# A change to a kernel

A Trainium2 kernel in Tile for eight cores. Each change is traced through the code before it is run; then its result is given, and at the end why.

## The inputs

From the reference program:

~~~python
kernel_name = 'mk_prb_d1_jaxref_r4_728603'
~~~

The reference program's inputs, by name, type and shape, before any split over the cores:

~~~text
L0_attn_x: bfloat16 [16, 1024, 256]
L0_attn_log_A: bfloat16 [256, 32]
L0_attn_B_w: bfloat16 [32, 256]
L0_attn_B_b: bfloat16 [32]
L0_attn_C_w: bfloat16 [32, 256]
L0_attn_C_b: bfloat16 [32]
L0_attn_D_skip: bfloat16 [256]
L0_attn_dt_w: bfloat16 [256, 256]
L0_attn_dt_b: bfloat16 [256]
L0_ffn_wg: bfloat16 [256, 8]
L0_ffn_w1: bfloat16 [8, 256, 1024]
L0_ffn_b1: bfloat16 [8, 1024]
L0_ffn_w2: bfloat16 [8, 1024, 256]
L0_ffn_b2: bfloat16 [8, 256]
~~~

## The kernel

This version passes the check below.

~~~python
import numpy as np
import concourse.bass as bass
import concourse.tile as tile
from concourse import mybir
from concourse.kernels.custom_comms.mesh import tile_mesh_allgather_device
BF = mybir.dt.bfloat16
F32 = mybir.dt.float32
I32 = mybir.dt.int32
U32 = mybir.dt.uint32
ACTF = mybir.ActivationFunctionType
OP = mybir.AluOpType
AX = mybir.AxisListType
NCORE = 8
S = 1024
D = 256
NST = 32
E = 8
H = 1024
NT = 16
CAP = 4096
NSLOT_T = 39
NG = 4
GN = NST // NG
def input_shard_spec():
    return {"L0_attn_x": (("core_a", "core_b", "hbm"), None, None)}
def kernel(tc: tile.TileContext, ins: dict, outs: list) -> None:
    nc = tc.nc
    x = ins["L0_attn_x"]
    out = outs[0]
    groups = [list(range(NCORE))]
    sel_d = nc.inline_tensor(
        np.kron(np.eye(4, dtype=np.float32), np.ones((1, 128), np.float32)), name="c_sel"
    )
    iota8_d = nc.inline_tensor(np.arange(8, dtype=np.float32)[None, :], name="c_iota8")
    iotaj_d = nc.inline_tensor(
        np.repeat(np.arange(40, dtype=np.float32), 8)[None, :], name="c_iotaj"
    )
    before_d = nc.inline_tensor(np.tril(np.ones((8, 8), np.float32), -1), name="c_before")
    from contextlib import ExitStack
    with ExitStack() as stk:
        cst = stk.enter_context(tc.tile_pool(name="cst", bufs=1))
        big = stk.enter_context(tc.tile_pool(name="big", bufs=1))
        tmp = stk.enter_context(tc.tile_pool(name="tmp", bufs=2))
        rep = stk.enter_context(tc.tile_pool(name="rep", bufs=GN + 2))
        lop = stk.enter_context(tc.tile_pool(name="lop", bufs=3))
        ysp = stk.enter_context(tc.tile_pool(name="ysp", bufs=2 * NG + 1))
        ffp = stk.enter_context(tc.tile_pool(name="ffp", bufs=2))
        dr = stk.enter_context(tc.tile_pool(name="dr", bufs=1, space=bass.MemoryType.DRAM))
        psU = stk.enter_context(tc.psum_pool(name="psU", bufs=2))
        psY = stk.enter_context(tc.psum_pool(name="psY", bufs=1))
        psM = stk.enter_context(tc.psum_pool(name="psM", bufs=2))
        def mtile(shape, dt=F32):
            return psM.tile(shape, dt, name="m", tag="m")
        nc.scalar.preload_act_table_set("natural_log_exp_and_others")
        x_sb = big.tile([128, NT, D], BF, name="x_sb", tag="x_sb")
        def load_x(eng, s, q):
            lo = s * 8 + q * 4
            eng.dma_start(
                out=x_sb[:, lo : lo + 4, :],
                in_=x[s, q * 512 : (q + 1) * 512, :].rearrange("(i p) d -> p i d", p=128),
            )
        load_x(nc.sync, 0, 0)
        dtw = tmp.tile([128, 2, D], BF, name="dtw", bufs=1)
        nc.scalar.dma_start(out=dtw[:], in_=ins["L0_attn_dt_w"][:, :].rearrange("(k p) d -> p k d", p=128))
        load_x(nc.scalar, 0, 1)
        bcw = tmp.tile([64, D], BF, name="bcw", bufs=1)
        nc.scalar.dma_start(out=bcw[0:32, :], in_=ins["L0_attn_B_w"][:, :])
        nc.scalar.dma_start(out=bcw[32:64, :], in_=ins["L0_attn_C_w"][:, :])
        dtb = cst.tile([128, 2], BF, name="dtb")
        nc.sync.dma_start(out=dtb[:], in_=ins["L0_attn_dt_b"][:].rearrange("(k p) -> p k", p=128))
        logA = tmp.tile([128, 2, NST], BF, name="logA", bufs=1)
        nc.sync.dma_start(out=logA[:], in_=ins["L0_attn_log_A"][:, :].rearrange("(k p) n -> p k n", p=128))
        bb = cst.tile([128, NST], BF, name="bb")
        nc.sync.dma_start(
            out=bb[:],
            in_=ins["L0_attn_B_b"][:].rearrange("(o n) -> o n", o=1).partition_broadcast(128).rearrange("p o n -> p (o n)"),
        )
        cb = cst.tile([32, 1], BF, name="cb")
        nc.sync.dma_start(out=cb[:], in_=ins["L0_attn_C_b"][:].rearrange("(p o) -> p o", o=1))
        load_x(nc.sync, 1, 0)
        load_x(nc.sync, 1, 1)
        wg = cst.tile([128, 2, E], BF, name="wg")
        nc.sync.dma_start(out=wg[:], in_=ins["L0_ffn_wg"][:, :].rearrange("(k p) e -> p k e", p=128))
        dsk = cst.tile([128, 2], BF, name="dsk")
        nc.sync.dma_start(out=dsk[:], in_=ins["L0_attn_D_skip"][:].rearrange("(k p) -> p k", p=128))
        iota8 = cst.tile([128, 8], F32, name="iota8")
        nc.sync.dma_start(out=iota8[:], in_=iota8_d[0:1, :].partition_broadcast(128).rearrange("p o e -> p (o e)"))
        iotaj = cst.tile([1, 40, 8], BF, name="iotaj")
        nc.gpsimd.memset(iotaj[:], 0.0)
        pid = nc.sync.partition_id()
        before = cst.tile([128, 8], F32, name="before")
        nc.sync.dma_start(
            out=before[:],
            in_=before_d[bass.ds(pid, 1), :].partition_broadcast(128).rearrange("p o e -> p (o e)"),
        )
        ones = cst.tile([128, 128], BF, name="ones")
        nc.gpsimd.memset(ones[:], 1.0)
        ident = cst.tile([128, 128], BF, name="ident")
        nc.gpsimd.affine_select(
            out=ident[:], in_=ones[:], pattern=[[1, 128]], compare_op=OP.is_equal, fill=0.0, base=0, channel_multiplier=-1
        )
        upper = cst.tile([128, 128], BF, name="upper")
        nc.gpsimd.affine_select(
            out=upper[:], in_=ones[:], pattern=[[1, 128]], compare_op=OP.is_gt, fill=0.0, base=0, channel_multiplier=-1
        )
        sel = cst.tile([128, 512], BF, name="sel")
        nc.gpsimd.memset(sel[:], 0.0)
        nc.gpsimd.dma_start(out=sel[0:4, :], in_=sel_d[:, :])
        nc.gpsimd.dma_start(out=iotaj[:], in_=iotaj_d[0:1, :].rearrange("o (j e) -> o j e", e=8))
        negA = cst.tile([128, 2, NST], F32, name="negA")
        dtb_f = cst.tile([128, 2], F32, name="dtb_f")
        nc.gpsimd.tensor_copy(dtb_f[:], dtb[:])
        cb_f = cst.tile([32, 1], F32, name="cb_f")
        dsk_f = cst.tile([128, 2], F32, name="dsk_f")
        diagD = cst.tile([128, 2, 128], BF, name="diagD")
        def late_consts():
            nc.gpsimd.tensor_copy(cb_f[:], cb[:])
            nc.gpsimd.tensor_scalar(negA[:], negA[:], -1.0, None, OP.mult)
            nc.gpsimd.tensor_copy(dsk_f[:], dsk[:])
            for k in range(2):
                nc.gpsimd.tensor_scalar(diagD[:, k, :], ident[:], dsk_f[:, k : k + 1], None, OP.mult)
        eps = cst.tile([128, 1], F32, name="eps")
        nc.vector.memset(eps[:], 1e-5)
        wT = cst.tile([128, 2, D], BF, name="wT")
        bcT = cst.tile([128, 2, 64], BF, name="bcT")
        pt = mtile([128, 2, D], BF)
        for k in range(2):
            for m in range(2):
                nc.tensor.transpose(pt[:, k, m * 128 : (m + 1) * 128], dtw[:, m, k * 128 : (k + 1) * 128], ident[:])
        nc.scalar.copy(wT[:], pt[:])
        pt = mtile([128, 2, 64], BF)
        for k in range(2):
            nc.tensor.transpose(pt[:, k, :], bcw[:, k * 128 : (k + 1) * 128], ident[0:64, 0:64])
        nc.scalar.copy(bcT[:], pt[:])
        mv = cst.tile([128, NT, 2], F32, name="mv")
        rstd = cst.tile([128, NT], F32, name="rstd")
        xn = big.tile([128, NT, D], BF, name="xn", tag="xn")
        xnT = big.tile([128, 2, NT * 128], BF, name="xnT")
        def stats(lo, hi):
            sts = []
            for i in range(lo, hi):
                st = tmp.tile([128, nc.vector.BN_STATS_DIM], F32, name="bnst", bufs=8)
                nc.vector.bn_stats(st[:], x_sb[:, i, :])
                sts.append(st)
            for i in range(lo, hi):
                nc.vector.bn_aggr(mv[:, i, :], sts[i - lo][:])
            lv = tmp.tile([128, 8], F32, name="lv")
            nc.scalar.activation(lv[:, 0 : hi - lo], mv[:, lo:hi, 1], ACTF.Ln, bias=eps[:])
            nc.scalar.activation(rstd[:, lo:hi], lv[:, 0 : hi - lo], ACTF.Exp, scale=-0.5)
        def normalise(lo, hi):
            for i in range(lo, hi):
                nc.vector.tensor_scalar(
                    xn[:, i, :], x_sb[:, i, :], mv[:, i, 0:1], rstd[:, i : i + 1], OP.subtract, OP.mult
                )
        def flip(dst, src, lo):
            p = mtile([128, 2, 512], BF)
            for k in range(2):
                for j in range(4):
                    nc.tensor.transpose(
                        p[:, k, j * 128 : (j + 1) * 128], src[:, lo + j, k * 128 : (k + 1) * 128], ident[:]
                    )
            nc.scalar.copy(dst[:, :, lo * 128 : (lo + 4) * 128], p[:])
        todo = {}
        def at(i, fn, *args):
            todo.setdefault(i, []).append((fn, args))
        dt = big.tile([128, 2, NT * 128], F32, name="dt")
        wTok = big.tile([128, NT, D], BF, name="wTok")
        b_sb = big.tile([128, NT, NST], BF, name="b_sb")
        c_dram = [dr.tile([NST, S], BF, name="c_dram%d" % s) for s in range(2)]
        pbs = {}
        def proj_b(s, nb):
            pb = pbs[s, nb] = mtile([128, 4, NST])
            lo = s * 8 + nb * 4
            for j in range(4):
                for k in range(2):
                    nc.tensor.matmul(
                        pb[:, j, :],
                        lhsT=xnT[:, k, (lo + j) * 128 : (lo + j + 1) * 128],
                        rhs=bcT[:, k, 0:32],
                        start=k == 0,
                        stop=k == 1,
                    )
        def bias_b(s, nb):
            lo = s * 8 + nb * 4
            nc.vector.tensor_tensor(
                b_sb[:, lo : lo + 4, :], pbs.pop((s, nb))[:], bb[:].unsqueeze(1).to_broadcast([128, 4, NST]), OP.add
            )
        def proj_c(s, nb):
            pc = mtile([32, 512])
            for k in range(2):
                nc.tensor.matmul(
                    pc[:],
                    lhsT=bcT[:, k, 32:64],
                    rhs=xnT[:, k, s * 1024 + nb * 512 : s * 1024 + (nb + 1) * 512],
                    start=k == 0,
                    stop=k == 1,
                )
            c_sb = tmp.tile([32, 512], BF, name="c_sb", tag="w")
            if s == 0:
                nc.vector.tensor_scalar(c_sb[:], pc[:], cb_f[:, 0:1], None, OP.add)
            else:
                nc.scalar.activation(c_sb[:], pc[:], ACTF.Identity, bias=cb_f[:, 0:1])
            nc.sync.dma_start(out=c_dram[s][:, nb * 512 : (nb + 1) * 512], in_=c_sb[:])
        def dt_z(s, hf, nb):
            cols = slice(s * 1024 + nb * 512, s * 1024 + (nb + 1) * 512)
            z = mtile([128, 512])
            for k in range(2):
                nc.tensor.matmul(
                    z[:], lhsT=wT[:, k, hf * 128 : (hf + 1) * 128], rhs=xnT[:, k, cols], start=k == 0, stop=k == 1
                )
            a = tmp.tile([128, 512], F32, name="sp_a")
            nc.scalar.activation(a[:], z[:], ACTF.Abs, bias=dtb_f[:, hf : hf + 1])
            return a, z
        def dt_e(hf, a, z):
            r = tmp.tile([128, 512], F32, name="sp_r")
            nc.vector.tensor_scalar(r[:], z[:], dtb_f[:, hf : hf + 1], 0.0, OP.add, OP.max)
            nc.scalar.activation(a[:], a[:], ACTF.Exp, scale=-1.0)
            nc.scalar.activation(a[:], a[:], ACTF.Ln, bias=1.0)
            return a, r
        def dt_w(s, hf, nb, eng, a, r):
            cols = slice(s * 1024 + nb * 512, s * 1024 + (nb + 1) * 512)
            eng.tensor_tensor(dt[:, hf, cols], r[:], a[:], OP.add)
            w = tmp.tile([128, 512], BF, name="w", tag="w")
            eng.tensor_tensor(w[:], dt[:, hf, cols], xnT[:, hf, cols], OP.mult)
            return w
        ZW = {}
        def dt_steps(t, s, hf, nb):
            k = (s, hf, nb)
            V = nc.vector
            def z():
                ZW[k] = dt_z(s, hf, nb)
            def e():
                ZW[k] = dt_e(hf, *ZW[k])
            def w():
                ZW[k] = dt_w(s, hf, nb, V, *ZW[k])
                cost["D"] += 1.9
            at(t, z)
            at(t + 1, e)
            at(t + 3, w)
            at(t + 4, lambda: proj_w(s, hf, nb, ZW.pop(k)))
        def proj_w(s, hf, nb, w):
            p = mtile([128, 4, 128], BF)
            for j in range(4):
                nc.tensor.transpose(p[:, j, :], w[:, j * 128 : (j + 1) * 128], ident[:])
            lo = s * 8 + nb * 4
            nc.scalar.copy(wTok[:, lo : lo + 4, hf * 128 : (hf + 1) * 128], p[:])
        y_parts = {}
        reps = {}
        cost = {"P": 0.0, "D": 0.0}
        def rep_load(s, n):
            nc.sync.dma_start(
                out=reps[s, n][0][:],
                in_=c_dram[s][n : n + 1, :].partition_broadcast(128).rearrange("p o t -> p (o t)"),
            )
        def rep_tiles(s, n, load=True):
            cr = rep.tile([128, 1024], BF, name="cr")
            dg = rep.tile([128, 8, 128], BF, name="dg")
            nc.gpsimd.affine_select(
                out=dg[:],
                in_=b_sb[:, s * 8 : (s + 1) * 8, n : n + 1].to_broadcast([128, 8, 128]),
                pattern=[[0, 8], [1, 128]],
                compare_op=OP.is_equal,
                fill=0.0,
                base=0,
                channel_multiplier=-1,
            )
            cost["P"] += 1.05
            reps[s, n] = cr, dg
            if load:
                rep_load(s, n)
        CUTS = ((0, 512), (512, 896), (896, 1024))
        units = [
            (s, g, hf, g * GN + q, 0, 1024)
            for s in range(2) for g in range(NG) for hf in range(2) for q in range(GN)
        ][: -2 * GN]
        NW = len(units)
        ends = []
        for lo, hi in CUTS:
            units += [(1, NG - 1, hf, (NG - 1) * GN + q, lo, hi) for hf in range(2) for q in range(GN)]
            ends.append(len(units) - 1)
        NU = len(units)
        carry = cst.tile([128, 2 * GN], BF, name="carry")
        def place(i):
            w = units[i][5] - units[i][4]
            per = 1024 // w
            k = 0 if i < NW else (i - NW) % per
            return i - k, per, k * w
        firsts = [i for i in range(NU) if place(i)[0] == i]
        a_at, u_at = {}, {}
        for k, f in enumerate(firsts):
            if k >= 3:
                a_at.setdefault(firsts[k - 3], []).append(f)
            if k >= 2:
                u_at.setdefault(firsts[k - 1] - 1, []).append(f)
        def shared(store, pool, i, dt_, name, bufs):
            f, per, off = place(i)
            if i == f:
                store["buf", name, f] = pool.tile([128, 1024], dt_, name=name, tag=name, bufs=bufs)
            w = units[i][5] - units[i][4]
            return store["buf", name, f][:, off : off + w]
        bufs_ = {}
        keep = {}
        def emit_k(i):
            if i in keep:
                nc.scalar.copy(*keep.pop(i))
        y_last = {}
        ab, uu, hh, hcs, ys_ps = {}, {}, {}, {}, {}
        def emit_a(i):
            if place(i)[0] != i:
                return
            for k in range(i, i + place(i)[1]):
                s, g, hf, n, lo, hi = units[k]
                t = shared(bufs_, lop, k, F32, "abar", 4)
                nc.scalar.activation(
                    t, dt[:, hf, s * 1024 + lo : s * 1024 + hi], ACTF.Exp, scale=negA[:, hf, n : n + 1]
                )
                ab[k] = t
        def emit_u(i):
            if place(i)[0] != i:
                return
            for k in range(i, i + place(i)[1]):
                s, g, hf, n, lo, hi = units[k]
                u = shared(bufs_, psU, k, F32, "u", 2)
                dg = reps[s, n][1]
                for j in range(lo // 128, hi // 128):
                    nc.tensor.matmul(
                        u[:, j * 128 - lo : (j + 1) * 128 - lo],
                        lhsT=wTok[:, s * 8 + j, hf * 128 : (hf + 1) * 128],
                        rhs=dg[:, j, :],
                        start=True,
                        stop=True,
                    )
                uu[k] = u
        def emit_s(i):
            s, g, hf, n, lo, hi = units[i]
            w = hi - lo
            h = shared(bufs_, lop, i, BF, "h", 4)
            c = hf * GN + n % GN
            nc.vector.tensor_tensor_scan(
                h, ab.pop(i), uu.pop(i), 0.0 if lo == 0 else carry[:, c : c + 1], OP.mult, OP.add
            )
            if hi < 1024:
                keep[i] = carry[:, c : c + 1], h[:, w - 1 : w]
            hh[i] = h
            cost["D"] += 0.06 + 2.133 * w / 1024
        def emit_h(i, eng):
            s, g, hf, n, lo, hi = units[i]
            hc = shared(bufs_, lop, i, BF, "hc", 4)
            eng.tensor_tensor(hc, hh.pop(i), reps[s, n][0][:, lo:hi], OP.mult)
            hcs[i] = hc
        def emit_n(i):
            s, g, hf, n, lo, hi = units[i]
            q = n - g * GN
            w = hi - lo
            blocks = [(b, min(b + 512, w)) for b in range(0, w, 512)]
            if q == 0:
                ys_ps[0] = [psY.tile([128, 512], F32, name="y%d" % nb) for nb in range(len(blocks))]
            hc = hcs.pop(i)
            for nb, (b0, b1) in enumerate(blocks):
                nc.tensor.matmul(
                    ys_ps[0][nb][:, 0 : b1 - b0], lhsT=ident[:], rhs=hc[:, b0:b1],
                    start=q == 0, stop=q == GN - 1,
                )
            if q == GN - 1:
                ys = ysp.tile([128, 1024], BF, name="ys")
                for nb, (b0, b1) in enumerate(blocks):
                    nc.scalar.copy(ys[:, b0:b1], ys_ps[0][nb][:, 0 : b1 - b0])
                if w == 1024:
                    y_parts[s, hf, g] = ys
                else:
                    for j in range(lo // 128, hi // 128):
                        y_last[hf, j] = ys[:, j * 128 - lo : (j + 1) * 128 - lo]
        gate = cst.tile([128, NT, 2], F32, name="gate")
        slot = cst.tile([128, NT, 2], I32, name="slot")
        te = cst.tile([1, 40], I32, name="te")
        xd = dr.tile([40 * 128, D], BF, name="xd")
        od = dr.tile([40 * 128, D], BF, name="od")
        R = {}
        sh = [128, NT, E]
        sh4 = [128, NT, 2, E]
        def r_tile(name, shape, dt_=F32, tag=None):
            R[name] = tmp.tile(shape, dt_, name="r_" + name, tag=tag or "r_" + name, bufs=1)
            return R[name]
        def router_0():
            zero = ffp.tile([128, 1024], BF, name="zero", tag="hT", bufs=3)
            nc.gpsimd.memset(zero[:], 0.0)
            nc.sync.dma_start(
                out=xd[:, :].rearrange("(a p b) d -> p a (b d)", p=128, b=4),
                in_=zero[:].unsqueeze(1).to_broadcast([128, 10, 1024]),
            )
            R["xT"] = big.tile([128, 2, NT * 128], BF, name="xT", tag="xT")
        def router_1():
            xT = R["xT"]
            pl = mtile([128, NT + 1, E])
            for j in range(NT):
                for k in range(2):
                    nc.tensor.matmul(
                        pl[:, j, :], lhsT=xT[:, k, j * 128 : (j + 1) * 128], rhs=wg[:, k, :], start=k == 0, stop=k == 1
                    )
            for k in range(2):
                nc.tensor.matmul(pl[:, NT, :], lhsT=ones[:], rhs=wg[:, k, :], start=k == 0, stop=k == 1)
            R["pl"] = pl
        def router_1b():
            pl = R["pl"]
            cs = r_tile("cs", [128, E])
            nc.vector.tensor_copy(cs[:], pl[:, NT, :])
            lg = r_tile("lg", sh)
            t1 = r_tile("t1", sh)
            nc.vector.tensor_tensor(
                t1[:], mv[:, :, 0:1].to_broadcast(sh), cs[:].unsqueeze(1).to_broadcast(sh), OP.mult
            )
            nc.vector.tensor_tensor(lg[:], pl[:, 0:NT, :], t1[:], OP.subtract)
            nc.vector.tensor_tensor(lg[:], lg[:], rstd[:].unsqueeze(2).to_broadcast(sh), OP.mult)
            r_tile("mx", [128, NT, 8])
            r_tile("ix", [128, NT, 8], U32)
            cost["D"] += 0.9
        def router_2(lo):
            for j in range(lo, lo + 8):
                nc.vector.max(R["mx"][:, j, :], R["lg"][:, j, :])
            for j in range(lo, lo + 8):
                nc.vector.max_index(R["ix"][:, j, :], R["mx"][:, j, :], R["lg"][:, j, :])
            cost["D"] += 1.25
        def router_3():
            mx, ix = R["mx"], R["ix"]
            ed = r_tile("ed", [128, NT])
            nc.vector.tensor_tensor(ed[:], mx[:, :, 1], mx[:, :, 0], OP.subtract)
            nc.scalar.activation(ed[:], ed[:], ACTF.Exp)
            ixf = r_tile("ixf", [128, NT, 2])
            nc.vector.tensor_copy(ixf[:], ix[:, :, 0:2])
            mask = r_tile("mask", sh4, BF)
            for k in range(2):
                nc.vector.tensor_tensor(
                    mask[:, :, k, :], iota8[:].unsqueeze(1).to_broadcast(sh),
                    ixf[:, :, k : k + 1].to_broadcast(sh), OP.is_equal,
                )
            pp = mtile([128, 2, NT, 2 * E])
            R["pp"] = pp
            mflat = mask[:].rearrange("p i k e -> p (i k e)")
            nc.tensor.matmul(pp[:, 0, :, :].rearrange("p i c -> p (i c)"), lhsT=upper[:], rhs=mflat, start=True, stop=True)
            nc.tensor.matmul(pp[:, 1, :, :].rearrange("p i c -> p (i c)"), lhsT=ones[:], rhs=mflat, start=True, stop=True)
            tot = r_tile("tot", [128, NT, 2 * E])
            pre = r_tile("pre", sh4)
            nc.scalar.copy(tot[:], pp[:, 1, :, :])
            nc.scalar.copy(pre[:].rearrange("p i k e -> p i (k e)"), pp[:, 0, :, :])
            cost["D"] += 1.0
        def router_4():
            tot, pre, ed = R["tot"], R["pre"], R["ed"]
            den = r_tile("den", [128, NT])
            nc.vector.tensor_scalar(den[:], ed[:], 1.0, None, OP.add)
            nc.vector.reciprocal(den[:], den[:])
            cum = tot
            for lv, stp in enumerate((1, 2, 4, 8)):
                nx = tmp.tile([128, NT, 2 * E], F32, name="cum%d" % (lv % 2), tag="cum%d" % (lv % 2), bufs=1)
                nc.vector.tensor_copy(nx[:, 0:stp, :], cum[:, 0:stp, :])
                nc.vector.tensor_tensor(nx[:, stp:, :], cum[:, stp:, :], cum[:, : NT - stp, :], OP.add)
                cum = nx
            grand = r_tile("grand", [128, 2, E])
            nc.vector.tensor_copy(grand[:], cum[:, NT - 1, :].rearrange("p (k e) -> p k e", k=2))
            pref = pre[:].rearrange("p i k e -> p i (k e)")
            nc.vector.tensor_tensor(pref, pref, cum[:], OP.add)
            nc.vector.tensor_tensor(pref, pref, tot[:], OP.subtract)
            every = r_tile("every", [128, 8, 2 * E])
            tile_mesh_allgather_device(
                tc, every[:], grand[:].rearrange("p k e -> p (k e)"), "R p f -> S p R f", replica_groups=groups
            )
            cost["D"] += 2.3
        def router_5():
            grand, pre, mask = R["grand"], R["pre"], R["mask"]
            ne = r_tile("ne", [128, E])
            nc.vector.tensor_tensor(ne[:], grand[:, 0, :], grand[:, 1, :], OP.add)
            nc.vector.tensor_scalar(ne[:], ne[:], 127.0, None, OP.add)
            nti = r_tile("nti", [128, E], I32)
            nc.vector.tensor_copy(nti[:], ne[:])
            nc.vector.tensor_single_scalar(nti[:], nti[:], 7, OP.arith_shift_right)
            ntf = r_tile("ntf", [128, E])
            nc.vector.tensor_copy(ntf[:], nti[:])
            one8 = r_tile("one8", [128, E])
            nc.vector.memset(one8[:], 1.0)
            inc = r_tile("inc", [128, E])
            nc.vector.tensor_tensor_scan(inc[:], one8[:], ntf[:], 0.0, OP.mult, OP.add)
            off = r_tile("off", [128, 2, E])
            nc.vector.tensor_tensor(off[:, 0, :], inc[:], ntf[:], OP.subtract)
            nc.vector.tensor_scalar(off[:, 0, :], off[:, 0, :], 128.0, None, OP.mult)
            nc.vector.tensor_tensor(off[:, 1, :], off[:, 0, :], grand[:, 0, :], OP.add)
            t2 = tmp.tile(sh4, F32, name="t2", tag="cum0", bufs=1)
            nc.vector.tensor_tensor(t2[:], pre[:], off[:].unsqueeze(1).to_broadcast(sh4), OP.add)
            nc.vector.tensor_tensor(t2[:], t2[:], mask[:], OP.mult)
            slf = r_tile("slf", [128, NT, 2])
            nc.vector.tensor_reduce(slf[:], t2[:], axis=AX.X, op=OP.add)
            nc.vector.tensor_copy(slot[:], slf[:])
            incb = r_tile("incb", [1, E], BF)
            nc.vector.tensor_copy(incb[:], inc[0:1, :])
            tge = r_tile("tge", [1, 40, 8], BF, tag="r_tot")
            nc.vector.tensor_tensor(tge[:], iotaj[:], incb[0:1, :].unsqueeze(1).to_broadcast([1, 40, 8]), OP.is_ge)
            tef = r_tile("tef", [1, 40])
            nc.vector.tensor_reduce(tef[:], tge[:], axis=AX.X, op=OP.add)
            nc.vector.tensor_scalar(tef[:], tef[:], 7.0, None, OP.min)
            nc.vector.tensor_copy(te[:], tef[:])
            cost["D"] += 3.0
        scattered = []
        def scatter(j):
            for k in range(2):
                w = nc.gpsimd.indirect_dma_start(
                    out=xd[:, :],
                    out_offset=bass.IndirectOffsetOnAxis(ap=slot[:, j, k : k + 1].bitcast(U32), axis=0),
                    in_=xn[:, j, :],
                    in_offset=None,
                )
                tc.declare_no_dep(w.ins, group="scatter", reason="the slots of two scatters differ")
                tc.add_to_no_dep_group("scatter", w.ins)
                scattered.append(w)
            cost["P"] += 1.95
        def router_6():
            every, pre, mask, ed, den = (R[k] for k in ("every", "pre", "mask", "ed", "den"))
            tv = r_tile("tv", [128, 8, 2 * E], tag="r_t1")
            nc.vector.tensor_tensor(tv[:], every[:], before[:].unsqueeze(2).to_broadcast([128, 8, 2 * E]), OP.mult)
            gp = r_tile("gp", [128, 2, E])
            nc.vector.tensor_reduce(
                gp[:].rearrange("p k e -> p (k e)"), tv[:].rearrange("p r c -> p c r"), axis=AX.X, op=OP.add
            )
            all0 = r_tile("all0", [128, E])
            nc.vector.tensor_reduce(all0[:], every[:, :, 0:E].rearrange("p r e -> p e r"), axis=AX.X, op=OP.add)
            nc.vector.tensor_tensor(gp[:, 1, :], gp[:, 1, :], all0[:], OP.add)
            nc.vector.tensor_tensor(pre[:], pre[:], gp[:].unsqueeze(1).to_broadcast(sh4), OP.add)
            nc.vector.tensor_tensor(pre[:], pre[:], mask[:], OP.mult)
            loc = r_tile("loc", [128, NT, 2])
            nc.vector.tensor_reduce(loc[:], pre[:], axis=AX.X, op=OP.add)
            nc.vector.tensor_scalar(loc[:], loc[:], float(CAP), None, OP.is_lt)
            nc.vector.tensor_tensor(gate[:, :, 0], den[:], loc[:, :, 0], OP.mult)
            nc.vector.tensor_tensor(ed[:], ed[:], den[:], OP.mult)
            nc.vector.tensor_tensor(gate[:, :, 1], ed[:], loc[:, :, 1], OP.mult)
            cost["D"] += 1.8
        w1, b1, w2, b2 = (ins["L0_ffn_" + k] for k in ("w1", "b1", "w2", "b2"))
        bias_t = [cst.tile([128, 128], BF, name="bias%d" % k) for k in range(4)]
        b2_t = [cst.tile([128, D], BF, name="b2_%d" % k) for k in range(4)]
        for t in bias_t:
            nc.gpsimd.memset(t[:], 0.0)
        F = {}
        b1r = cst.tile([64, 128], BF, name="b1r")
        nc.sync.dma_start(out=b1r[:], in_=b1[:, :].rearrange("e (k p) -> (e k) p", p=128))
        b1T = cst.tile([128, 64], F32, name="b1T")
        b1_t = [cst.tile([128, 4], F32, name="b1_%d" % k) for k in range(4)]
        def b1_flip():
            p = mtile([128, 64], BF)
            nc.tensor.transpose(p[:], b1r[:], ident[0:64, 0:64])
            nc.scalar.copy(b1T[:], p[:])
        def ffn_load(j):
            ev = nc.sync.value_load(te[0:1, j : j + 1], min_val=0, max_val=7)
            if j % 4 < 2:
                w12 = ffp.tile([128, 4096], BF, name="w12", tag="w12")
            else:
                w12 = big.tile([128, 4096], BF, name="w12", tag="xn" if j % 4 == 2 else "x_sb")
            w1s = w12[:, 0:2048].rearrange("p (k h) -> p k h", k=2)
            w2s = w12[:, 2048:4096].rearrange("p (k d) -> p k d", k=8)
            nc.sync.dma_start(out=w1s, in_=w1[bass.ds(ev, 1), :, :].rearrange("o (k p) h -> p (o k) h", p=128))
            nc.sync.dma_start(out=w2s, in_=w2[bass.ds(ev, 1), :, :].rearrange("o (k p) d -> p (o k) d", p=128))
            bs = bias_t[j % 4]
            nc.sync.dma_start(out=b1_t[j % 4][:], in_=b1T[:, bass.ds(ev * 8 + 4, 4)])
            nc.sync.dma_start(
                out=bs[0:4, :], in_=b1[bass.ds(ev, 1), 0:512].rearrange("o (k p) -> (o k) p", p=128)
            )
            nc.sync.dma_start(
                out=b2_t[j % 4][:],
                in_=b2[bass.ds(ev, 1), :].partition_broadcast(128).rearrange("p o d -> p (o d)"),
            )
            F[j] = [w1s, w2s, bs]
        G = {}
        def ffn_rows(p):
            n = min(2, NSLOT_T - 2 * p)
            xg = ffp.tile([128, 2, D], BF, name="xg", bufs=2)
            rd = nc.sync.dma_start(
                out=xg[:, 0:n, :], in_=xd[2 * p * 128 : (2 * p + n) * 128, :].rearrange("(a p) d -> p a d", p=128)
            )
            for w in scattered:
                tc.add_manual_dep(
                    rd.ins, w.ins.name,
                    mybir.DependencyInfo(mybir.DependencyClass.Sync, mybir.DependencyReason.DATA),
                    reason="rows of the slots",
                )
            G[p] = xg
        def ffn_flip(p):
            xg = G[p]
            n = min(2, NSLOT_T - 2 * p)
            t = mtile([128, 2, 2, 128], BF)
            for a in range(n):
                for k in range(2):
                    nc.tensor.transpose(t[:, a, k, :], xg[:, a, k * 128 : (k + 1) * 128], ident[:])
            xgT = ffp.tile([128, 2, 2, 128], BF, name="xgT", bufs=2)
            nc.scalar.copy(xgT[:, 0:n], t[:, 0:n])
            G[p] = xgT
        def ffn_up(j, q):
            if q == 0:
                F[j].append(ffp.tile([128, 8, 128], BF, name="hT", bufs=3))
            w1s, w2s, bs, hT = F[j]
            xgT = G[j // 2]
            p = mtile([128, 4, 128])
            if q == 0:
                nc.tensor.matmul(
                    p[:].rearrange("p a b -> p (a b)"), lhsT=bs[:, 0:128], rhs=sel[:],
                    start=True, stop=False, skip_group_check=True,
                )
            for c in range(4):
                for k in range(2):
                    nc.tensor.matmul(
                        p[:, c, :],
                        lhsT=w1s[:, k, (q * 4 + c) * 128 : (q * 4 + c + 1) * 128],
                        rhs=xgT[:, j % 2, k, :],
                        start=q == 1 and k == 0,
                        stop=k == 1 and (c == 3 or q == 1),
                        skip_group_check=True,
                    )
            if q == 0:
                nc.scalar.activation(hT[:, 0:4, :], p[:], ACTF.Relu)
            else:
                for c in range(4):
                    nc.scalar.activation(
                        hT[:, 4 + c, :], p[:, c, :], ACTF.Relu, bias=b1_t[j % 4][:, c : c + 1]
                    )
        def ffn_down(j):
            w1s, w2s, bs, hT = F.pop(j)
            p = mtile([128, D])
            for c in range(8):
                nc.tensor.matmul(p[:], lhsT=hT[:, c, :], rhs=w2s[:, c, :], start=c == 0, stop=c == 7)
            o = ffp.tile([128, D], BF, name="o_sb")
            add_b2[j] = o, p, w2s
        add_b2 = {}
        def ffn_out(j):
            o, p, w2s = add_b2.pop(j)
            nc.vector.tensor_tensor(o[:], p[:], b2_t[j % 4][:], OP.add)
            cost["D"] += 0.33
            nc.sync.dma_start(out=od[j * 128 : (j + 1) * 128, :], in_=o[:])
        of = {}
        gath = {}
        def gather(i):
            if i % 8 == 0:
                gath["all"] = big.tile([128, 16, D], BF, name="go", tag="xn" if i == 0 else "x_sb")
            for k in range(2):
                go = gath["all"][:, (i % 8) * 2 + k, :]
                nc.gpsimd.indirect_dma_start(
                    out=go,
                    out_offset=None,
                    in_=od[:, :],
                    in_offset=bass.IndirectOffsetOnAxis(ap=slot[:, i, k : k + 1].bitcast(U32), axis=0),
                )
                gath[i, k] = go
            cost["P"] += 1.95
        def begin():
            both = big.tile([128, 2, 8, D], BF, name="both", tag="xT")
            of[0], of[1] = both[:, 0, :, :], both[:, 1, :, :]
        xs = {}
        def load_again(i):
            s, j = divmod(i, 8)
            xs[i] = ffp.tile([128, D], BF, name="xs")
            nc.sync.dma_start(out=xs[i][:], in_=x[s, j * 128 : (j + 1) * 128, :])
        def stem(i, more):
            s, j = divmod(i, 8)
            gs = range(NG) if s == 0 else range(NG - 1)
            p = mtile([128, D])
            nc.tensor.matmul(p[:], lhsT=ident[:], rhs=xs.pop(i)[:], start=True, stop=False, skip_group_check=True)
            if more:
                nc.tensor.matmul(p[:], lhsT=ident[:], rhs=of[s][:, j, :], start=False, stop=False, skip_group_check=True)
            for hf in range(2):
                nc.tensor.matmul(
                    p[:, hf * 128 : (hf + 1) * 128], lhsT=xnT[:, hf, i * 128 : (i + 1) * 128], rhs=diagD[:, hf, :],
                    start=False, stop=False, skip_group_check=True,
                )
            for hf in range(2):
                for g in gs:
                    nc.tensor.matmul(
                        p[:, hf * 128 : (hf + 1) * 128],
                        lhsT=y_parts[s, hf, g][:, j * 128 : (j + 1) * 128],
                        rhs=ident[:],
                        start=False, stop=hf == 1 and g == gs[-1], skip_group_check=True,
                    )
            nc.scalar.copy(of[s][:, j, :], p[:])
        def experts(i, more):
            s, j = divmod(i, 8)
            p = mtile([128, D])
            if more:
                nc.tensor.matmul(p[:], lhsT=ident[:], rhs=of[s][:, j, :], start=True, stop=False, skip_group_check=True)
            for k in range(2):
                go = gath.pop((i, k))
                dgt = ffp.tile([128, 128], BF, name="dgt", bufs=4)
                nc.scalar.activation(dgt[:], ident[:], ACTF.Copy, scale=gate[:, i, k : k + 1])
                nc.tensor.matmul(
                    p[:], lhsT=dgt[:], rhs=go, start=k == 0 and not more, stop=k == 1, skip_group_check=True
                )
            nc.scalar.copy(of[s][:, j, :], p[:])
        def total_last(j):
            p = mtile([128, D])
            nc.tensor.matmul(p[:], lhsT=ident[:], rhs=of[1][:, j, :], start=True, stop=False, skip_group_check=True)
            for hf in range(2):
                nc.tensor.matmul(
                    p[:, hf * 128 : (hf + 1) * 128],
                    lhsT=y_last[hf, j],
                    rhs=ident[:],
                    start=False, stop=hf == 1, skip_group_check=True,
                )
            nc.scalar.copy(of[1][:, j, :], p[:])
        def send(s, j0, n):
            every = ffp.tile([128, NCORE, n * D], BF, name="every", tag="w12")
            tile_mesh_allgather_device(
                tc, every[:], of[s][:, j0 : j0 + n, :].rearrange("p j d -> p (j d)"),
                "R p f -> S p R f", replica_groups=groups,
            )
            o4 = out[:, :, :].rearrange("(r s) (j p) d -> s j p r d", s=2, p=128)
            for q in range(n):
                nc.sync.dma_start(out=o4[s, j0 + q], in_=every[:, :, q * D : (q + 1) * D])
        ET = mybir.EngineType
        R0 = 3
        F0 = R0 + 29
        def when(i):
            return sum(2.5 if k < NW else 0.13 + 2.67 * (units[k][5] - units[k][4]) / 1024 for k in range(min(i, NU))) + (
                2.0 * max(0, i - NU)
            )
        def after(i, us):
            k = i
            while when(k) < when(i) + us:
                k += 1
            return k
        dt_steps(0, 0, 1, 0)
        dt_steps(1, 0, 1, 1)
        at(0, stats, 8, 12)
        at(1, stats, 12, 16)
        at(3, normalise, 8, 12)
        at(4, normalise, 12, 16)
        at(R0, router_0)
        at(R0 + 14, b1_flip)
        for q in range(4):
            at(R0 + q, lambda q=q: flip(R["xT"], x_sb, q * 4))
        at(R0 + 4, router_1)
        at(R0 + 5, router_1b)
        at(R0 + 5, flip, xnT, xn, 8)
        at(R0 + 6, router_2, 0)
        at(R0 + 7, flip, xnT, xn, 12)
        at(R0 + 7, router_2, 8)
        at(R0 + 8, router_3)
        at(R0 + 9, router_4)
        at(R0 + 10, router_5)
        for j in range(NT):
            at(R0 + 11 + (j * 4) // 5, scatter, j)
        at(R0 + 16, router_6)
        steps = R0 + 9
        for hf in range(2):
            for nb in range(2):
                dt_steps(steps, 1, hf, nb)
                steps += 2
        for nb in range(2):
            at(steps + 2 * nb, proj_b, 1, nb)
            at(steps + 2 * nb + 1, bias_b, 1, nb)
            at(steps + 4 + nb, proj_c, 1, nb)
        for j in range(NSLOT_T):
            f = F0 + 2 * j
            if j % 2 == 0:
                at(f - 4, ffn_rows, j // 2)
                at(f - 2, ffn_flip, j // 2)
            at(f - 3, ffn_load, j)
            at(f, ffn_up, j, 0)
            at(f + 1, ffn_up, j, 1)
            at(f + 3, ffn_down, j)
            at(f + 4, ffn_out, j)
        G0 = F0 + 2 * NSLOT_T + 4
        at(65, begin)
        for j in range(8):
            at(65 + (3 * j) // 2, load_again, j)
            at(67 + (3 * j) // 2, stem, j, False)
        for j in range(8):
            at(112 + j, load_again, 8 + j)
            at(114 + j, stem, 8 + j, False)
        done = [after(G0, 1.95 * (j + 1) + 4.5) for j in range(NT)]
        for j in range(NT):
            at(G0 + j, gather, j)
            at(done[j], experts, j, True)
        for pr in range(4):
            at(max(done[2 * pr + 1] + 2, G0 + 10 + 3 * pr), send, 0, 2 * pr, 2)
        for (lo, hi), e in zip(CUTS, ends):
            e = max(e + 3, done[7 + hi // 128] + 1)
            for j in range(lo // 128, hi // 128):
                at(e, total_last, j)
            for j in range(lo // 128, hi // 128, 2):
                at(e + 1, send, 1, j, min(2, hi // 128 - j))
        with tc.manual_schedule(engines={ET.PE, ET.Activation, ET.DVE, ET.Pool}):
            V = nc.vector
            stats(0, 4)
            normalise(0, 4)
            flip(xnT, xn, 0)
            nc.scalar.activation(negA[:], logA[:], ACTF.Exp)
            late_consts()
            stats(4, 8)
            normalise(4, 8)
            z00 = dt_e(0, *dt_z(0, 0, 0))
            w00 = dt_w(0, 0, 0, V, *z00)
            flip(xnT, xn, 4)
            proj_b(0, 0)
            bias_b(0, 0)
            proj_c(0, 0)
            proj_w(0, 0, 0, w00)
            z01 = dt_z(0, 0, 1)
            proj_b(0, 1)
            z01 = dt_e(0, *z01)
            bias_b(0, 1)
            proj_c(0, 1)
            w01 = dt_w(0, 0, 1, V, *z01)
            for n in range(GN):
                rep_tiles(0, n, load=False)
            emit_a(0)
            proj_w(0, 0, 1, w01)
            emit_u(0)
            emit_a(1)
            for n in range(GN):
                rep_load(0, n)
            emit_u(1)
            emit_a(2)
            cost["P"] = 4.0
            cost["D"] = 0.0
            late = []
            lag = []
            for i in range(NU):
                w = (units[i][5] - units[i][4]) / 1024
                emit_s(i)
                for fn in late:
                    fn()
                late = []
                if cost["P"] + 2.08 * w <= cost["D"] + 1.0 and i < G0 - 2:
                    emit_h(i, nc.gpsimd)
                    cost["P"] += 0.07 + 2.01 * w
                else:
                    late.append(lambda i=i: emit_h(i, nc.vector))
                    cost["D"] += 0.07 + 0.54 * w
                if i >= 2:
                    emit_n(i - 2)
                for f in u_at.get(i, []):
                    emit_u(f)
                q = i % (2 * GN)
                nxt = i // (2 * GN) + 1
                if nxt < 2 * NG:
                    s2, g2 = divmod(nxt, NG)
                    if 5 <= q < 7:
                        rep_tiles(s2, g2 * GN + q - 5)
                    elif 9 <= q < 15:
                        rep_tiles(s2, g2 * GN + q - 7)
                work = todo.pop(i, [])
                for fn, args in work[:1]:
                    fn(*args)
                for f in a_at.get(i, []):
                    emit_a(f)
                emit_k(i - 1)
                for fn, args in work[1:]:
                    fn(*args)
            for fn in late:
                fn()
            emit_n(NU - 2)
            emit_n(NU - 1)
            for i in sorted(todo):
                for fn, args in todo[i]:
                    fn(*args)
~~~

## The check

Each version is built for the chip and then run in the instruction-level simulator with its race detector on. The run must end, and the outputs must be finite and agree with the reference within bounds. A version can fail by a data race, a semaphore race, a deadlock, NaN or inf, wrong values, a read of memory that it has not written, or a refusal by the build. The simulator fills memory that was never written with NaN and refuses most reads of bytes that still belong to an earlier tile. Tile gives a tile its slot at its first write; tiles of one tag take their slots in the order in which the code first writes them, while other ready work may be reordered; a deadlock over slots is found when the kernel is built.

## Change 1, to the kernel above

~~~diff
--- before.py
+++ after.py
@@ -3,6 +3,7 @@
 import concourse.tile as tile
 from concourse import mybir
 from concourse.kernels.custom_comms.mesh import tile_mesh_allgather_device
+from concourse.replica_groups import CoreAddress, get_dma_mask_from_physical, logical_to_physical_core_id
 BF = mybir.dt.bfloat16
 F32 = mybir.dt.float32
 I32 = mybir.dt.int32
@@ -28,6 +29,7 @@
     x = ins["L0_attn_x"]
     out = outs[0]
     groups = [list(range(NCORE))]
+    ET = mybir.EngineType
     sel_d = nc.inline_tensor(
         np.kron(np.eye(4, dtype=np.float32), np.ones((1, 128), np.float32)), name="c_sel"
     )
@@ -699,14 +701,26 @@
             nc.scalar.copy(of[1][:, j, :], p[:])
         def send(s, j0, n):
             every = ffp.tile([128, NCORE, n * D], BF, name="every", tag="w12")
-            tile_mesh_allgather_device(
-                tc, every[:], of[s][:, j0 : j0 + n, :].rearrange("p j d -> p (j d)"),
-                "R p f -> S p R f", replica_groups=groups,
-            )
+            src = of[s][:, j0 : j0 + n, :].rearrange("p j d -> p (j d)")
+            with tc.collective(
+                replica_groups=groups, shared_outs=[every[:]], sems=1, alternate_barrier_sems=True
+            ) as cc:
+                for arm in tc.SwitchCoreId([ET.Pool], n=512):
+                    rank = arm.logical % NCORE
+                    chip = [
+                        logical_to_physical_core_id(arm.logical - rank + r, arm.node_id_4) for r in range(NCORE)
+                    ]
+                    masks = [get_dma_mask_from_physical(c, chip[0]) for c in chip]
+                    home = CoreAddress.from_physical(chip[0])
+                    cc.remote_dma(
+                        every[:, rank, :], src, remote_sem=cc.sems[0],
+                        pid=home.pnc, routing_id=home.rid, dma_engine_mask=masks[rank],
+                    )
+                    if rank == 0:
+                        cc.wait_inc(cc.sems[0], sum(bin(m).count("1") for m in masks), acquire=[every[:]])
             o4 = out[:, :, :].rearrange("(r s) (j p) d -> s j p r d", s=2, p=128)
             for q in range(n):
                 nc.sync.dma_start(out=o4[s, j0 + q], in_=every[:, :, q * D : (q + 1) * D])
-        ET = mybir.EngineType
         R0 = 3
         F0 = R0 + 29
         def when(i):
~~~

### Trace

1. The diff, hunk by hunk.
 - Import hunk: adds `CoreAddress`, `get_dma_mask_from_physical` and `logical_to_physical_core_id`. No buffer is touched.
 - Hunk at `groups`: adds `ET = mybir.EngineType` near the top of `kernel`.
 - Hunk in `send`: the call to `tile_mesh_allgather_device` is replaced by a `tc.collective` with one semaphore and a `SwitchCoreId` on Pool. It touches `every` (pool `ffp`, tag `w12`), `src` (a slice of `of[s]`) and `cc.sems[0]`.
 - Same hunk, end: the later `ET` line is removed. The output DMAs from `every` to `out` stay as context lines.

2. Names. `send` uses `ET.Pool`, and `with tc.manual_schedule(engines={ET.PE, ...})` uses `ET` later in the same function. Both follow the new assignment. `groups`, `NCORE` and `D` are unchanged. The local name `src` hides nothing in `send`. Closed.

3. How often `send` runs. For s = 0, `for pr in range(4)` gives j0 = 0, 2, 4, 6 with n = 2. For s = 1 the cuts give tiles 0..3, 4..6 and 7, so the calls are (0,2), (2,2), (4,2), (6,1) and (7,1). That makes nine collectives, all on every core and in the same order.

4. Shapes. With n = 2, `every` is [128, 8, 512] bf16, which is 8192 bytes per partition, the same as `w12` at 4096 bf16. With n = 1 it is 4096 bytes and fits the same slot. `every[:, rank, :]` is [128, n*D], and `src` is [128, n*D] after the rearrange. The shapes agree, the dtypes are both BF, and the operands are in SBUF. The space is unchanged.

5. Destination of the remote writes. Is each core still written by all eight? The lines are
 `home = CoreAddress.from_physical(chip[0])` and `pid=home.pnc, routing_id=home.rid`.
 `chip[0]` is the physical id of logical core `arm.logical - rank + 0`.
 - Arm logical 0: rank 0, chip[0] is core 0; it writes `every[:, 0, :]` on core 0.
 - Arm logical 3: rank 3, `arm.logical - rank` is 0, so it writes `every[:, 3, :]` on core 0.
 - Arm logical 7: rank 7, so it writes `every[:, 7, :]` on core 0.
 Each core issues exactly one `cc.remote_dma`, and its target is always rank 0 of its group of eight. For arms 8..511 the same formula yields the first core of their own group.
 After one round, core 0 has all eight slices. Cores 1 to 7 have received none, not even their own slice, since rank 3 sends its slice only to core 0.

6. Semaphore count on rank 0. The wait is `sum(bin(m).count("1") for m in masks)`, the number of set bits over eight masks. Each sender passes `masks[rank]`, computed from its own physical core and `chip[0]`; the home arm computes the same list since `chip` is the same. If each engine of a mask posts one increment, the sum matches. The Trainium skill says that each participating engine's last descriptor posts a +1 that lands after that engine's data, in its page on DMA. For a remote DMA with a mask the code of `cc.remote_dma` is left out. Nothing printed contradicts the count, and no over-wait shows on home.

7. Waits on ranks 1 to 7. The only wait is under `if rank == 0:`, with `acquire=[every[:]]`. Can the others hang? They have no data wait, and nothing increments `cc.sems[0]` on them. So no printed wait starves there.

8. Can home's semaphore race between successive collectives? A peer no longer waits for anybody's data, so it may reach the next `send` early. The entry handshake of `tc.collective` with `alternate_barrier_sems=True` would have to hold it back. Its code is left out, so that remains an open possibility and not a finding. The reuse of `every` on home needs the same handshake: the slot is read by `nc.sync.dma_start(out=o4[s, j0 + q], in_=every[...])` before a later tile of tag `w12` takes it.

9. Engine. The arms run on Pool, where `gather` also issues its indirect DMAs. A remote DMA from SBUF to SBUF needs no PSUM port. `src` is in `both`, written by `nc.scalar.copy(of[s][:, j, :], p[:])` in `experts` or `total_last`, emitted before the corresponding `send` (at `done + 2` or later, and at e + 1 after e). No later line rewrites those columns for that s, so a slow remote read of `src` does not meet an overwrite. Closed.

10. The reads after the collective. The retained lines are outside the switch:
 `for q in range(n): nc.sync.dma_start(out=o4[s, j0 + q], in_=every[:, :, q * D : (q + 1) * D])`.
 They have no test of the rank, so all eight cores execute them. On core 0 the read covers eight slices that step 5 shows written. On core 3 the read covers [128, 8, 256] of `every`: who wrote those bytes under that name? Before the change the allgather, with its pattern `"R p f -> S p R f"`, delivered every rank's slice to each destination. Now no `remote_dma` targets core 3, and no local copy fills `every` there. No writer exists on ranks 1 to 7.

11. What those bytes hold. Tag `w12` has two slots in `ffp`. They carried expert weights for j % 4 in {0, 1}, the last being j = 36 and j = 37. On cores 1 to 7 the first two `every` tiles take over those slots without a physical write. The first read then finds bytes still belonging to the weight tile. `shared_outs=[every[:]]` can give the tile its slot for scheduling, but it is a declaration and moves no bytes. The simulator refuses such a read; were the old bytes let through, weights would land in `out` on seven cores, finite but wrong.

12. Could it not matter because only the first core's `out` is compared? `input_shard_spec` shards `x` over the cores, and the code writes all 16 rows (`"(r s)"`) of `out` on each core. Which copies are compared is not printed. Even so, the faulty read itself happens on seven cores in the first `send`, ahead of any comparison.

13. Weighing. The certain fault is the output DMA on ranks 1 to 7 reading an `every` that nobody wrote there, in the first `send(0, 0, 2)`. It does not depend on the schedule. The handshake question of step 8 is only possible and comes later. Wrong values would follow only if the stale read were allowed. The forecast is a refused read of bytes that still hold another tile's data, with some chance that only the home core's result counts and the version passes.

Verdict before the run: it reads memory that it has not written, or goes out of bounds (chance of passing: 15 in 100).

### Result

The version read memory that it had not written, or went out of bounds.

~~~text
concourse.bass_interp.WorkerFailure: Worker process crashed during simulation: 3 (exit code 1), 5 (exit code 1), 6 (exit code 1), 7 (exit code 1), 8 (exit code 1)
Worker 3 raised RuntimeError: Attempt to read data for sbuf tensor every_5800 (id: 825) accessed memory that's potentially conflicting with
- w12_5018 (line 552, id: 723)
(The other workers' errors are in this exception's `raised`, and on stderr.)
~~~

## Why change 1 failed

Another version passed the same check. Against the failing version:

~~~diff
--- before.py
+++ after.py
@@ -699,13 +699,14 @@
                     start=False, stop=hf == 1, skip_group_check=True,
                 )
             nc.scalar.copy(of[1][:, j, :], p[:])
+        o4 = out[:, :, :].rearrange("(r s) (j p) d -> s j p r d", s=2, p=128)
         def send(s, j0, n):
             every = ffp.tile([128, NCORE, n * D], BF, name="every", tag="w12")
             src = of[s][:, j0 : j0 + n, :].rearrange("p j d -> p (j d)")
             with tc.collective(
                 replica_groups=groups, shared_outs=[every[:]], sems=1, alternate_barrier_sems=True
             ) as cc:
-                for arm in tc.SwitchCoreId([ET.Pool], n=512):
+                for arm in tc.SwitchCoreId([ET.Pool, ET.SP], n=512):
                     rank = arm.logical % NCORE
                     chip = [
                         logical_to_physical_core_id(arm.logical - rank + r, arm.node_id_4) for r in range(NCORE)
@@ -718,9 +719,8 @@
                     )
                     if rank == 0:
                         cc.wait_inc(cc.sems[0], sum(bin(m).count("1") for m in masks), acquire=[every[:]])
-            o4 = out[:, :, :].rearrange("(r s) (j p) d -> s j p r d", s=2, p=128)
-            for q in range(n):
-                nc.sync.dma_start(out=o4[s, j0 + q], in_=every[:, :, q * D : (q + 1) * D])
+                        for q in range(n):
+                            nc.sync.dma_start(out=o4[s, j0 + q], in_=every[:, :, q * D : (q + 1) * D])
         R0 = 3
         F0 = R0 + 29
         def when(i):
~~~

The cause is a gather to one core followed by a read on all eight. Every arm takes `home = CoreAddress.from_physical(chip[0])`, and `chip[0]` is the physical id of logical core `arm.logical - rank`, rank 0 of the group. So the eight `cc.remote_dma` calls of one `send` all write the `every` of rank 0; ranks 1 to 7 receive no byte.

The loop `nc.sync.dma_start(out=o4[s, j0 + q], in_=every[:, :, q * D : (q + 1) * D])` stands after the switch, without a test of the rank. On ranks 1 to 7 it reads a `w12` slot that nothing has rewritten since the expert weights. The message names this pair on worker 3: `every_5800` against `w12_5018`. That it is the first `send` is likely; the message does not say.

The deciding rule, that bytes of an earlier tile may not be read, comes from the check and the message; the missing writer comes from the code.

The second hunk moves the loop under `if rank == 0:`, and the first adds `ET.SP` to the switch so that `nc.sync` can issue there. This cures the read: only the core that received the slices reads them.

A chip has no such refusal. By the code, ranks 1 to 7 would copy stale slot bytes into their own `out`: wrong there, while rank 0's reads are of delivered data.

The trace in hindsight. The forecast was right. Step 5 (all writes go to rank 0) and step 10 (all cores read) decided it; step 11 named the conflicting tile's tag.

Step 7 is false in "The only wait is under `if rank == 0:`": `cc.wait_inc` there executes no wait, it makes later reads and writes of `every` on that core wait for the count. Its "They have no data wait, and nothing increments `cc.sems[0]` on them" is false too: a dependent after the join, such as the retained reads of `every`, waits for the largest count over the arms, and the join pads ranks 1 to 7 up to it, without any data arriving. Its conclusion, no starvation on ranks 1 to 7, agrees with the result.

Steps 6 and 8 rested on left-out lines. The passing version keeps the same count and handshake, so neither fails the check there. Step 12's doubt about which copies are compared did not decide this run: the read was refused first.

To carry over. When an allgather becomes a gather to one core, list every read of the receive buffer left outside the rank test, and ask for each rank who writes those bytes on that core.
